# A change to a kernel

A Trainium2 kernel in Tile for eight cores. Each change is traced through the code before it is run; then its result is given, and at the end why.

## The inputs

From the reference program:

~~~python
kernel_name = 'mk_conv_seq_d1_conv_nchw256_70c581'
~~~

The reference program's inputs, by name, type and shape, before any split over the cores:

~~~text
x: bfloat16 [8, 256, 160, 160]
L0_conv_fusion_w: bfloat16 [256, 1024]
L0_conv_fusion_b: bfloat16 [256]
L0_conv_bn1_g: bfloat16 [256]
L0_conv_bn1_b: bfloat16 [256]
L0_conv_bn1_m: bfloat16 [256]
L0_conv_bn1_v: bfloat16 [256]
L0_conv_sa_w: bfloat16 [1, 2, 7, 7]
L0_conv_ca_w1: bfloat16 [16, 256]
L0_conv_ca_w2: bfloat16 [256, 16]
L0_conv_proj_w: bfloat16 [1024, 256]
L0_conv_proj_b: bfloat16 [1024]
L0_conv_bn2_g: bfloat16 [1024]
L0_conv_bn2_b: bfloat16 [1024]
L0_conv_bn2_m: bfloat16 [1024]
L0_conv_bn2_v: bfloat16 [1024]
~~~

## The kernel

This version passes the check below.

~~~python
import numpy as np
import concourse.bass as bass
from concourse import mybir
from concourse.expressions import smax, smin
from concourse.libnrt import (
    PhysicalAddress,
    get_dma_mask_from_physical,
    logical_to_physical_core_id,
)
BF = mybir.dt.bfloat16
F32 = mybir.dt.float32
ALU = mybir.AluOpType
ACTF = mybir.ActivationFunctionType
AX = mybir.AxisListType
POOL = mybir.EngineType.Pool
PE, DVE, ACT, SP = (mybir.EngineType.PE, mybir.EngineType.DVE, mybir.EngineType.Activation, mybir.EngineType.SP)
NIMG = 8
NB = 4
NX = 3
CRED = 2
EPS = 1e-5
def input_shard_spec():
    return {}
def kernel(tc, ins, outs):
    nc = tc.nc
    out = outs[0]
    x = ins["x"]
    pre = "L0_conv_"
    pid = nc.sync.partition_id()
    groups = [list(range(8))]
    table = np.zeros((8, 80, 16), np.float32)
    for r in range(8):
        for j in range(16):
            if 0 <= 10 * r - 3 + j < 80:
                table[r, :, j] = 1.0
    mask_d = nc.inline_tensor(table, name="rowmask")
    from contextlib import ExitStack
    with ExitStack() as es:
        cp = es.enter_context(tc.sbuf_pool(name="const", bufs=1))
        rp = es.enter_context(tc.sbuf_pool(name="recv", bufs=1))
        ps = es.enter_context(tc.psum_pool(name="ps", bufs=4))
        ps1 = es.enter_context(tc.psum_pool(name="ps1", bufs=1))
        wp = es.enter_context(tc.sbuf_pool(name="work", bufs=2, reuse_waits="tile"))
        w1p_ = es.enter_context(tc.sbuf_pool(name="work1", bufs=1, reuse_waits="tile"))
        recvs = [rp.tile([128, 7, 1600], BF, name=f"recv{i}") for i in range(NB)]
        ev_t = rp.tile([128, 8, 128], F32, name="ev")
        xms = [rp.tile([128, 2, 20, 160], BF, name=f"xm{i}") for i in range(NX)]
        xh = rp.tile([128, 2, 12, 160], BF, name="xh")
        cc = es.enter_context(tc.collective(
            replica_groups=groups, shared_outs=[r[:] for r in recvs + xms] + [ev_t[:], xh[:]],
            sems=2 * NB + 4 + NIMG))
        rs, cs = cc.sems[:NB], cc.sems[NB : 2 * NB]
        xs, xc = cc.sems[2 * NB : 2 * NB + 2], cc.sems[2 * NB + 2 : 2 * NB + 4]
        bs = cc.sems[2 * NB + 4 :]
        share = smin(smax(pid - 1, 0), 5)
        def xview(b):
            return x[b].rearrange("(t p) h w -> p t h w", p=128)
        def load_x(b):
            nc.sync.dma_start(out=xms[b % NX][:], in_=xview(b)[:, :, bass.ds(pid * 20, 20), :])
        def load_h(b):
            nc.sync.dma_start(out=xh[:, :, 0:6], in_=xview(b)[:, :, bass.ds(smax(pid * 20 - 6, 0), 6), :])
            nc.sync.dma_start(out=xh[:, :, 6:12], in_=xview(b)[:, :, bass.ds(smin(pid * 20 + 20, 154), 6), :])
        es_setup = ExitStack()
        sp = es_setup.enter_context(tc.sbuf_pool(name="setup", bufs=1))
        es_man = ExitStack()
        es.enter_context(tc.manual_schedule(engines={PE, DVE, ACT, SP}))
        fw = sp.tile([128, 2, 4, 256], BF, name="fw")
        nc.scalar.dma_start(out=fw[:], in_=ins[pre + "fusion_w"].rearrange("(o p) (s c) -> p o s c", p=128, s=4))
        bnr1 = sp.tile([10, 128], BF, name="bnr1")
        bnr2 = sp.tile([40, 128], BF, name="bnr2")
        for i, n in enumerate(["fusion_b", "bn1_g", "bn1_b", "bn1_m", "bn1_v"]):
            nc.sync.dma_start(out=bnr1[2 * i : 2 * i + 2, :], in_=ins[pre + n].rearrange("(k p) -> k p", p=128))
        load_x(0)
        load_h(0)
        mask = cp.tile([80, 16], F32, name="mask")
        nc.sync.dma_start(out=mask[:], in_=mask_d[bass.ds(pid, 1), :, :].rearrange("a p j -> (a p) j"))
        sawT = sp.tile([7, 14], BF, name="sawT")
        nc.gpsimd.dma_start(out=sawT[:], in_=ins[pre + "sa_w"].rearrange("a m y x -> x (a m y)"))
        w1 = sp.tile([16, 256], BF, name="w1")
        nc.gpsimd.dma_start(out=w1[:], in_=ins[pre + "ca_w1"][:, :])
        w2 = sp.tile([128, 2, 16], BF, name="w2")
        nc.gpsimd.dma_start(out=w2[:], in_=ins[pre + "ca_w2"].rearrange("(o p) k -> p o k", p=128))
        for i, n in enumerate(["proj_b", "bn2_g", "bn2_b", "bn2_m", "bn2_v"]):
            nc.gpsimd.dma_start(out=bnr2[8 * i : 8 * i + 8, :], in_=ins[pre + n].rearrange("(k p) -> k p", p=128))
        pw = sp.tile([128, 8, 256], BF, name="pw")
        nc.sync.dma_start(out=pw[:], in_=ins[pre + "proj_w"].rearrange("(k p) c -> p k c", p=128))
        load_x(1)
        ones_b = cp.tile([128, 128], BF, name="ones_b")
        nc.vector.memset(ones_b[:], 1.0)
        ones_f = sp.tile([128, 176], F32, name="ones_f")
        nc.vector.memset(ones_f[:], 1.0)
        sq0 = sp.tile([128, 1], F32, name="sq0")
        nc.scalar.sqrt(out=sq0[:], in_=ones_f[:, 0:1])
        id_f = cp.tile([128, 128], F32, name="id_f")
        nc.gpsimd.affine_select(out=id_f[:], in_=ones_f[:, :128], pattern=[[1, 128]], compare_op=ALU.is_equal,
                                fill=0.0, base=0, channel_multiplier=-1)
        id_b = cp.tile([128, 128], BF, name="id_b")
        nc.vector.tensor_copy(out=id_b[:], in_=id_f[:])
        idn_b = sp.tile([128, 128], BF, name="idn_b")
        nc.vector.tensor_scalar(out=idn_b[:], in0=id_f[:], scalar1=-1.0, scalar2=None, op0=ALU.mult)
        iw = sp.tile([7, 176], BF, name="iw")
        nc.gpsimd.affine_select(out=iw[:], in_=ones_f[0:7, :], pattern=[[1, 176]], compare_op=ALU.is_equal,
                                fill=0.0, base=-80, channel_multiplier=-1)
        mean_c = cp.tile([128, 1], BF, name="mean_c")
        nc.vector.memset(mean_c[:], 1.0 / 256.0)
        warm = ps.tile([128, 128], F32, name="warm", tag="mm")
        for _ in range(36):
            nc.tensor.matmul(warm[:], lhsT=ones_b[:], rhs=ones_b[:], start=True, stop=True)
        sign = [[1, 1, 1, 1], [1, 1, -1, -1], [1, -1, 1, -1], [1, -1, -1, 1]]
        wT = cp.tile([128, 4, 2, 256], BF, name="wT")
        for ph in range(4):
            pt = ps.tile([128, 2, 2, 128], F32, name="pt", tag="mm")
            for ct in range(2):
                for ot in range(2):
                    for s in range(4):
                        nc.tensor.matmul(pt[:, ct, ot, :], lhsT=fw[:, ot, s, ct * 128 : (ct + 1) * 128],
                                         rhs=(id_b if sign[ph][s] > 0 else idn_b)[:],
                                         start=(s == 0), stop=(s == 3))
            nc.vector.tensor_copy(out=wT[:, ph].rearrange("p t o -> p (t o)"), in_=pt[:].rearrange("p a b c -> p (a b c)"))
        sc1 = cp.tile([128, 2], F32, name="sc1")
        bi1 = cp.tile([128, 2], F32, name="bi1")
        sc2 = cp.tile([128, 8], F32, name="sc2")
        bi2 = cp.tile([128, 8], F32, name="bi2")
        def batchnorm(rows, n, sc, bi, half_bias):
            bnp = ps1.tile([128, 5 * n], BF, name="bnp", tag="sm")
            nc.tensor.transpose(bnp[:], rows[:], id_b[0 : 5 * n, 0 : 5 * n])
            vt = sp.tile([128, 5 * n], F32, name=f"vt{n}")
            nc.vector.tensor_copy(out=vt[:], in_=bnp[:])
            cb, g, be, m, v = [vt[:, i * n : (i + 1) * n] for i in range(5)]
            sd_ = sp.tile([128, n], F32, name=f"sd{n}")
            nc.vector.tensor_scalar(out=sd_[:], in0=v, scalar1=EPS, scalar2=None, op0=ALU.add)
            nc.scalar.sqrt(out=sd_[:], in_=sd_[:])
            t = sp.tile([128, n], F32, name=f"bt{n}")
            nc.vector.tensor_tensor(out=t[:], in0=cb, in1=m, op=ALU.subtract)
            nc.vector.reciprocal(out=sd_[:], in_=sd_[:])
            inv = sp.tile([128, n], F32, name=f"inv{n}")
            nc.vector.tensor_tensor(out=inv[:], in0=g, in1=sd_[:], op=ALU.mult)
            nc.vector.tensor_scalar(out=sc[:], in0=inv[:], scalar1=0.5, scalar2=None, op0=ALU.mult)
            nc.vector.tensor_tensor(out=t[:], in0=t[:], in1=inv[:], op=ALU.mult)
            nc.vector.tensor_tensor(out=t[:], in0=t[:], in1=be, op=ALU.add)
            nc.vector.tensor_scalar(out=bi[:], in0=t[:], scalar1=half_bias, scalar2=None, op0=ALU.mult)
        band = cp.tile([80, 14, 80], BF, name="band")
        def band_part(c0):
            n = min(32, 80 - c0)
            bp = ps.tile([80, 32, 14], F32, name="bp", tag="mm")
            for k in range(n):
                co = c0 + k
                nc.tensor.matmul(bp[:, k, :], lhsT=iw[:, 83 - co : 163 - co], rhs=sawT[:], start=True, stop=True)
            nc.scalar.copy(out=band[:, :, c0 : c0 + n], in_=bp[:, :n, :].rearrange("p c m -> p m c"))
        w1T = cp.tile([128, 2, 16], F32, name="w1T")
        w2T = cp.tile([16, 256], F32, name="w2T")
        pwT = cp.tile([128, 2, 1024], BF, name="pwT")
        def mlp_weights():
            w1p = ps1.tile([128, 2, 16], BF, name="w1p", tag="sm")
            for t in range(2):
                nc.tensor.transpose(w1p[:, t, :], w1[:, t * 128 : (t + 1) * 128], id_b[0:16, 0:16])
            nc.scalar.copy(out=w1T[:], in_=w1p[:])
            w2p = ps1.tile([16, 2, 128], BF, name="w2p", tag="sm")
            for t in range(2):
                nc.tensor.transpose(w2p[:, t, :], w2[:, t, :], id_b[:])
            nc.scalar.copy(out=w2T[:], in_=w2p[:].rearrange("k t o -> k (t o)"))
        def proj_weights(ct):
            pp = ps.tile([128, 1024], BF, name="pp", tag="mm")
            for k in range(8):
                nc.tensor.transpose(pp[:, k * 128 : (k + 1) * 128], pw[:, k, ct * 128 : (ct + 1) * 128], id_b[:])
            nc.scalar.copy(out=pwT[:, ct, :], in_=pp[:])
        fused_, fh_, fm_, so_, st_, mean_, mx_, sd_t, sts_, pws_, rt_ = ({} for _ in range(11))
        def conv1x1(n, which, ot):
            if n not in fused_:
                fused_[n] = w1p_.tile([128, 2, 10, 80], BF, name="fused")
                fh_[n] = w1p_.tile([128, 2, 6, 80], BF, name="fh")
                fm_[n] = w1p_.tile([128, 16, 80], BF, name="fm")
            src, r0, rows, dst, d0 = {"h": (xh, 0, 6, fh_[n], 0), 0: (xms[n % NX], 0, 5, fused_[n], 0),
                                      1: (xms[n % NX], 10, 5, fused_[n], 5)}[which]
            acc = ps.tile([128, rows, 80], F32, name="acc", tag="mm")
            for k in range(8):
                ph, ct = k // 2, k % 2
                dy, dx = ph // 2, ph % 2
                nc.tensor.matmul(
                    acc[:], lhsT=wT[:, ph, ct, ot * 128 : (ot + 1) * 128],
                    rhs=src[:, ct, r0 + dy : r0 + 2 * rows : 2, dx::2],
                    start=(k == 0), stop=(k == 7))
            nc.scalar.activation(out=dst[:, ot, d0 : d0 + rows, :], in_=acc[:], func=ACTF.Relu,
                                 scale=sc1[:, ot : ot + 1], bias=bi1[:, ot : ot + 1])
        def halves_max(n, which):
            for dst, src in {"h": ((slice(0, 3), fh_[n][:, :, 0:3]), (slice(13, 16), fh_[n][:, :, 3:6])),
                             0: ((slice(3, 8), fused_[n][:, :, 0:5]),), 1: ((slice(8, 13), fused_[n][:, :, 5:10]),)}[which]:
                nc.vector.tensor_tensor(out=fm_[n][:, dst, :], in0=src[:, 0], in1=src[:, 1], op=ALU.max)
        def row(n, j, ot):
            if j < 3:
                return fh_[n][:, ot, j, :]
            if j >= 13:
                return fh_[n][:, ot, j - 10, :]
            return fused_[n][:, ot, j - 3, :]
        def pool_rows(n, g):
            if g == 0:
                mean_[n] = ps1.tile([80, 16], F32, name="mean_p", tag="sm")
                mx_[n] = wp.tile([80, 16], F32, name="mx")
            for j in range(8 * g, 8 * g + 8):
                for ot in range(2):
                    nc.tensor.matmul(mean_[n][:, j : j + 1], lhsT=row(n, j, ot), rhs=mean_c[:],
                                     start=(ot == 0), stop=(ot == 1))
            tr = ps1.tile([80, 8, 128], BF, name="tr")
            for k in range(8):
                nc.tensor.transpose(tr[:, k, :], fm_[n][:, 8 * g + k, :], id_b[:])
            nc.vector.tensor_reduce(out=mx_[n][:, 8 * g : 8 * g + 8], in_=tr[:], axis=AX.X, op=ALU.max)
        def conv7(n):
            mp = wp.tile([80, 2, 16], BF, name="mp")
            nc.vector.tensor_tensor(out=mp[:, 0, :], in0=mean_[n][:], in1=mask[:], op=ALU.mult)
            nc.vector.tensor_tensor(out=mp[:, 1, :], in0=mx_[n][:], in1=mask[:], op=ALU.mult)
            cv = ps1.tile([80, 10], F32, name="cv", tag="sm")
            for i in range(14):
                nc.tensor.matmul(cv[:], lhsT=band[:, i, :], rhs=mp[:, i // 7, i % 7 : i % 7 + 10],
                                 start=(i == 0), stop=(i == 13))
            sg = wp.tile([80, 10], F32, name="sg")
            nc.scalar.activation(out=sg[:], in_=cv[:], func=ACTF.Sigmoid)
            sd = w1p_.tile([80, 10, 80], BF, name="sd")
            for c in range(2):
                nc.vector.tensor_tensor(out=sd[:, 5 * c : 5 * c + 5], in0=id_b[0:80, 0:80].unsqueeze(1).to_broadcast([80, 5, 80]),
                                        in1=sg[:, 5 * c : 5 * c + 5].unsqueeze(2).to_broadcast([80, 5, 80]), op=ALU.mult)
            sd_t[n] = sd
        def spatial(n):
            sb = ps1.tile([128, 2, 512], F32, name="sb", tag="pair")
            for c in range(2):
                nc.tensor.matmul(sb[:, c, 0:400], lhsT=ones_b[0:80, :], rhs=sd_t[n][:, 5 * c : 5 * c + 5, :], start=True, stop=True)
            so = wp.tile([128, 2, 800], BF, name="so")
            st = wp.tile([128, 4], F32, name="st")
            for ot in range(2):
                nc.vector.scalar_tensor_tensor(
                    out=so[:, ot].rearrange("p (a b) -> p a b", a=2),
                    in0=fused_[n][:, ot].rearrange("p (a r) w -> p a (r w)", a=2), scalar=1.0,
                    in1=sb[:, :, 0:400], op0=ALU.mult, op1=ALU.mult, accum_out=st[:, ot : ot + 1])
            hm = w1p_.tile([128, 2, 400], BF, name="hm")
            nc.vector.tensor_tensor(out=hm[:], in0=so[:, :, 0:400], in1=so[:, :, 400:800], op=ALU.max)
            nc.vector.tensor_reduce(out=st[:, 2:4], in_=hm[:], axis=AX.X, op=ALU.max)
            so_[n], st_[n] = so, st
        def stats0(n):
            stp = ps1.tile([4, 128], F32, name="stp", tag="sm")
            nc.tensor.transpose(stp[:], st_[n][:], id_f[:])
            stT = wp.tile([4, 128], F32, name="stT")
            nc.vector.tensor_copy(out=stT[:], in_=stp[:])
            sts_[n] = stT
        def stats1(n):
            p0 = 32 * (n % 4)
            ev = ev_t[p0 : p0 + 4]
            inc = cc.remote_dma_broadcast_einops(ev, sts_[n][:], remote_sem=bs[n], repeat="R p c -> S p R c")
            cc.wait_inc(bs[n], inc, acquire=[ev])
        def channel0(n):
            p0 = 32 * (n % 4)
            rt = ps.tile([128, 8, 4], F32, name="rt", tag="mm")
            for r in range(8):
                nc.tensor.transpose(rt[:, r, :], ev_t[p0 : p0 + 4, r, :], id_f[p0 : p0 + 4, p0 : p0 + 4])
            pv = wp.tile([128, 2, 2], F32, name="pv")
            nc.vector.tensor_reduce(out=pv[:, :, 0], in_=rt[:, :, 0:2].rearrange("p r k -> p k r"), axis=AX.X, op=ALU.add)
            nc.vector.tensor_reduce(out=pv[:, :, 1], in_=rt[:, :, 2:4].rearrange("p r k -> p k r"), axis=AX.X, op=ALU.max)
            nc.vector.tensor_scalar(out=pv[:, :, 0], in0=pv[:, :, 0], scalar1=1.0 / 6400.0, scalar2=None, op0=ALU.mult)
            rt_[n] = pv
        def channel1(n):
            pv = rt_[n]
            hpz = ps.tile([16, 2], F32, name="hpz", tag="mm")
            for t in range(2):
                nc.tensor.matmul(hpz[:], lhsT=w1T[:, t, :], rhs=pv[:, t, :], start=(t == 0), stop=(t == 1))
            hr = wp.tile([16, 2], F32, name="hr")
            hs = wp.tile([16, 1], F32, name="hs")
            nc.scalar.activation(out=hr[:], in_=hpz[:], func=ACTF.Relu, accum_out=hs[:])
            rt_[n] = hs
        def channel2(n):
            cm_p = ps.tile([128, 2], F32, name="cm_p", tag="mm")
            for t in range(2):
                nc.tensor.matmul(cm_p[:, t : t + 1], lhsT=w2T[:, t * 128 : (t + 1) * 128], rhs=rt_[n][:], start=True, stop=True)
            chm = wp.tile([128, 2], F32, name="chm")
            nc.scalar.activation(out=chm[:], in_=cm_p[:], func=ACTF.Sigmoid)
            w = wp.tile([128, 2, 1024], BF, name="pws")
            for t in range(2):
                nc.vector.tensor_scalar(out=w[:, t, :], in0=pwT[:, t, :], scalar1=chm[:, t : t + 1], scalar2=None, op0=ALU.mult)
            pws_[n] = w
        def to_rank0(arm):
            dst = logical_to_physical_core_id(arm.logical - arm.logical % 8)
            pa = PhysicalAddress.from_phys(dst)
            return dict(pid=pa.pnc, routing_id=pa.rid, dma_engine_mask=get_dma_mask_from_physical(arm.pa.phys, dst))
        def engines_from(arm, r):
            src = logical_to_physical_core_id(arm.logical - arm.logical % 8 + r)
            return bin(get_dma_mask_from_physical(src, arm.pa.phys)).count("1")
        def credit(sem, aps):
            sig = cc.remote_sem_update_broadcast(sem, release=aps)
            assert sig.ins.remote_sem_inc() == 8 * CRED
            cc.wait_inc(sem, CRED, acquire=aps)
        def send(q, mine):
            recv = recvs[q % NB]
            for arm in tc.SwitchCoreId([POOL], n=128):
                rank = arm.logical % 8
                if rank:
                    if q >= NB:
                        cc.wait_inc(cs[q % NB], CRED, block_collective=True)
                    cc.remote_dma(recv[:, rank - 1], mine, remote_sem=rs[q % NB], **to_rank0(arm))
                else:
                    if q >= NB:
                        credit(cs[q % NB], [recv[:]])
                    cc.wait_inc(rs[q % NB], sum(engines_from(arm, r) for r in range(1, 8)), acquire=[recv[:]])
        def load_next(m):
            fx = fxp.tile([128, 1, 10, 160], BF, name="fx")
            with tc.If(pid > 0):
                nc.sync.dma_start(out=fx[:], in_=xview(m)[:, bass.ds(share % 2, 1), bass.ds(share // 2 * 10, 10), :])
                load_h(m)
                load_x(m)
            fx_[m] = fx
        def forward(m):
            xm, fx = xms[m % NX], fx_[m]
            for arm in tc.SwitchCoreId([POOL], n=128):
                rank = arm.logical % 8
                if rank and rank < 7:
                    cc.wait_inc(xc[m % 2], CRED, block_collective=True)
                    t, r0 = (rank - 1) % 2, (rank - 1) // 2 * 10
                    o, i = (xm[:, t, r0 : r0 + 10, :], fx[:, 0]) if r0 < 20 else (xh[:, t, 6:12, :], fx[:, 0, 0:6])
                    cc.remote_dma(o, i, remote_sem=xs[m % 2], **to_rank0(arm))
                elif rank:
                    cc.wait_inc(xc[m % 2], CRED, acquire=[xm[:]])
                else:
                    credit(xc[m % 2], [xm[:], xh[:]])
                    cc.wait_inc(xs[m % 2], sum(engines_from(arm, r) for r in range(1, 7)), acquire=[xm[:], xh[:]])
        prs, obs, fx_ = {}, {}, {}
        def proj(b, u, s):
            c, t = u // 2, u % 2
            so, w = so_[b], pws_[b]
            if s == 0:
                prs[b, u] = wp.tile([128, 2, 2, 400], BF, name="pr")
            pr = prs[b, u]
            acc = ps.tile([128, 400], F32, name="acc", tag="mm")
            for ct in range(2):
                nc.tensor.matmul(acc[:], lhsT=w[:, ct, s * 256 + t * 128 : s * 256 + t * 128 + 128],
                                 rhs=so[:, ct, c * 400 : (c + 1) * 400], start=(ct == 0), stop=(ct == 1))
            k = s * 2 + t
            nc.scalar.activation(out=pr[:, s // 2, s % 2, :], in_=acc[:], func=ACTF.Relu,
                                 scale=sc2[:, k : k + 1], bias=bi2[:, k : k + 1])
        def idwt(b, u):
            c, t = u // 2, u % 2
            pr, m = prs[b, u], xms[b % NX]
            tu = w1p_.tile([128, 2, 2, 400], BF, name="tu")
            vv = w1p_.tile([128, 2, 2, 400], BF, name="vv")
            nc.vector.tensor_tensor(out=tu[:, 0], in0=pr[:, :, 0], in1=pr[:, :, 1], op=ALU.add)
            nc.vector.tensor_tensor(out=tu[:, 1], in0=pr[:, :, 0], in1=pr[:, :, 1], op=ALU.subtract)
            nc.vector.tensor_tensor(out=vv[:, :, 0], in0=tu[:, :, 0], in1=tu[:, :, 1], op=ALU.add)
            nc.vector.tensor_tensor(out=vv[:, :, 1], in0=tu[:, :, 0], in1=tu[:, :, 1], op=ALU.subtract)
            ob = op.tile([128, 1600], BF, name="obt")
            o4 = ob[:].rearrange("p (r y c z) -> p r y c z", r=5, y=2, z=2)
            x4 = m[:, t, 10 * c : 10 * c + 10, :].rearrange("p (r y) (c z) -> p r y c z", y=2, z=2)
            for dy in range(2):
                nc.vector.tensor_tensor(out=o4[:, :, dy], in0=vv[:, dy].rearrange("p z (r c) -> p r c z", r=5),
                                        in1=x4[:, :, dy], op=ALU.add)
            obs[b, u] = ob
        def emit(b, u):
            c, t = u // 2, u % 2
            q = b * 4 + u
            ob = obs[b, u]
            send(q, ob[:])
            ov = out[b, t * 128 : (t + 1) * 128].rearrange("p (r h y) w -> p r h (y w)", r=8, h=2)
            recv, last = recvs[q % NB], recvs[(q - 1) % NB]
            with tc.If(pid == 0):
                if q:
                    nc.sync.clobber_nop([nc.sync.lower_ap(last[:, 0:4])])
                nc.sync.dma_start(out=ov[:, 0, c], in_=ob[:])
                nc.sync.dma_start(out=ov[:, 1:5, c], in_=recv[:, 0:4])
                if q:
                    nc.sync.clobber_nop([nc.sync.lower_ap(last[:, 4:7])])
                nc.sync.dma_start(out=ov[:, 5:8, c], in_=recv[:, 4:7])
        def P(b, u):
            return [lambda s=s: proj(b, u, s) for s in range(4)]
        def A(n, *which):
            return [lambda w=w, ot=ot: conv1x1(n, w, ot) for w in which for ot in range(2)] if n < NIMG else []
        def F(n, f, *args):
            if n < NIMG:
                f(n, *args)
        def run(*streams):
            todo = [((i + 0.5) / len(s), k, f) for k, s in enumerate(streams) for i, f in enumerate(s)]
            for _, _, f in sorted(todo, key=lambda e: e[:2]):
                f()
        batchnorm(bnr1, 2, sc1, bi1, 1.0)
        sg0 = sp.tile([128, 1], F32, name="sg0")
        run(A(0, 0))
        halves_max(0, 0)
        run(A(0, "h"))
        halves_max(0, "h")
        load_h(1)
        batchnorm(bnr2, 8, sc2, bi2, 0.5)
        nc.scalar.activation(out=sg0[:], in_=ones_f[:, 0:1], func=ACTF.Sigmoid)
        pool_rows(0, 0)
        run(A(0, 1))
        halves_max(0, 1)
        for c0 in (0, 32, 64):
            band_part(c0)
        pool_rows(0, 1)
        mlp_weights()
        conv7(0)
        proj_weights(0)
        proj_weights(1)
        spatial(0)
        stats0(0)
        stats1(0)
        es_setup.close()
        op = es.enter_context(tc.sbuf_pool(name="ob", bufs=3, reuse_waits="tile"))
        fxp = es.enter_context(tc.sbuf_pool(name="fx", bufs=1, reuse_waits="tile"))
        run(A(1, "h"))
        load_h(2)
        load_x(2)
        run(A(1, 0)[:1])
        channel0(0)
        channel1(0)
        channel2(0)
        run(P(0, 0))
        run(A(1, 0)[1:])
        idwt(0, 0)
        emit(0, 0)
        run(P(0, 1), A(1, 1))
        halves_max(1, "h")
        halves_max(1, 0)
        idwt(0, 1)
        emit(0, 1)
        halves_max(1, 1)
        pool_rows(1, 0)
        pool_rows(1, 1)
        run(P(0, 2))
        conv7(1)
        idwt(0, 2)
        emit(0, 2)
        run(P(0, 3))
        spatial(1)
        stats0(1)
        idwt(0, 3)
        stats1(1)
        emit(0, 3)
        run(A(2, "h", 0, 1))
        for w in ("h", 0, 1):
            halves_max(2, w)
        pool_rows(2, 0)
        channel0(1)
        channel1(1)
        channel2(1)
        pool_rows(2, 1)
        conv7(2)
        for b in range(1, NIMG):
            n, m = b + 1, b + 2
            if m < NIMG:
                load_next(m)
            F(n, spatial)
            run(P(b, 0))
            F(n, stats0)
            idwt(b, 0)
            emit(b, 0)
            if m < NIMG:
                forward(m)
            F(n, stats1)
            run(P(b, 1))
            idwt(b, 1)
            emit(b, 1)
            run(P(b, 2), A(m, "h", 0))
            idwt(b, 2)
            emit(b, 2)
            F(m, halves_max, "h")
            F(m, halves_max, 0)
            F(m, pool_rows, 0)
            run(P(b, 3), A(m, 1))
            F(m, halves_max, 1)
            F(n, channel0)
            F(m, pool_rows, 1)
            F(n, channel1)
            F(n, channel2)
            idwt(b, 3)
            emit(b, 3)
            F(m, conv7)
~~~

## The check

Each version is built for the chip and then run in the instruction-level simulator with its race detector on. The run must end, and the outputs must be finite and agree with the reference within bounds. A version can fail by a data race, a semaphore race, a deadlock, NaN or inf, wrong values, a read of memory that it has not written, or a refusal by the build. The simulator fills memory that was never written with NaN and refuses most reads of bytes that still belong to an earlier tile. Tile gives a tile its slot at its first write; tiles of one tag take their slots in the order in which the code first writes them, while other ready work may be reordered; a deadlock over slots is found when the kernel is built. The race detector takes semaphore waits and drains, with what follows from them, as order. Queue order serves between TensorE's matmuls and transposes, except in the row-tile case below; on another engine it does not order a compute instruction's write after an earlier compute instruction's read, whatever the distance. It also counts as data races, when nothing orders them, two engines on one PSUM bank and 32-partition quadrant, reads included; two matmuls from different row tiles of one tiling mode into one bank and quadrant; and two Pool instructions in which different Q7 cores both read or both write the same 16 partitions, the cores being counted from each operand's start partition. A wait on an engine's compute instruction covers its earlier compute instructions. Most reads of SBUF or PSUM bytes last written under another tensor's name are refused, padding included.

## Change 1, to the kernel above

~~~diff
--- before.py
+++ after.py
@@ -57,6 +57,9 @@
             return x[b].rearrange("(t p) h w -> p t h w", p=128)
         def load_x(b):
             nc.sync.dma_start(out=xms[b % NX][:], in_=xview(b)[:, :, bass.ds(pid * 20, 20), :])
+        def load_x0():
+            for c in range(2):
+                nc.sync.dma_start(out=xms[0][:, :, 10 * c : 10 * c + 10], in_=xview(0)[:, :, bass.ds(pid * 20 + 10 * c, 10), :])
         def load_h(b):
             nc.sync.dma_start(out=xh[:, :, 0:6], in_=xview(b)[:, :, bass.ds(smax(pid * 20 - 6, 0), 6), :])
             nc.sync.dma_start(out=xh[:, :, 6:12], in_=xview(b)[:, :, bass.ds(smin(pid * 20 + 20, 154), 6), :])
@@ -64,13 +67,24 @@
         sp = es_setup.enter_context(tc.sbuf_pool(name="setup", bufs=1))
         es_man = ExitStack()
         es.enter_context(tc.manual_schedule(engines={PE, DVE, ACT, SP}))
+        ones_b = cp.tile([128, 128], BF, name="ones_b")
+        nc.vector.memset(ones_b[:], 1.0)
+        ones_f = sp.tile([128, 176], F32, name="ones_f")
+        nc.vector.memset(ones_f[:], 1.0)
+        sq0 = sp.tile([128, 1], F32, name="sq0")
+        id_f = cp.tile([128, 128], F32, name="id_f")
+        nc.gpsimd.affine_select(out=id_f[:], in_=ones_f[:, :128], pattern=[[1, 128]], compare_op=ALU.is_equal,
+                                fill=0.0, base=0, channel_multiplier=-1)
+        iw = sp.tile([7, 176], BF, name="iw")
+        nc.gpsimd.affine_select(out=iw[:], in_=ones_f[0:7, :], pattern=[[1, 176]], compare_op=ALU.is_equal,
+                                fill=0.0, base=-80, channel_multiplier=-1)
         fw = sp.tile([128, 2, 4, 256], BF, name="fw")
         nc.scalar.dma_start(out=fw[:], in_=ins[pre + "fusion_w"].rearrange("(o p) (s c) -> p o s c", p=128, s=4))
         bnr1 = sp.tile([10, 128], BF, name="bnr1")
         bnr2 = sp.tile([40, 128], BF, name="bnr2")
         for i, n in enumerate(["fusion_b", "bn1_g", "bn1_b", "bn1_m", "bn1_v"]):
-            nc.sync.dma_start(out=bnr1[2 * i : 2 * i + 2, :], in_=ins[pre + n].rearrange("(k p) -> k p", p=128))
-        load_x(0)
+            nc.scalar.dma_start(out=bnr1[2 * i : 2 * i + 2, :], in_=ins[pre + n].rearrange("(k p) -> k p", p=128))
+        load_x0()
         load_h(0)
         mask = cp.tile([80, 16], F32, name="mask")
         nc.sync.dma_start(out=mask[:], in_=mask_d[bass.ds(pid, 1), :, :].rearrange("a p j -> (a p) j"))
@@ -85,26 +99,15 @@
         pw = sp.tile([128, 8, 256], BF, name="pw")
         nc.sync.dma_start(out=pw[:], in_=ins[pre + "proj_w"].rearrange("(k p) c -> p k c", p=128))
         load_x(1)
-        ones_b = cp.tile([128, 128], BF, name="ones_b")
-        nc.vector.memset(ones_b[:], 1.0)
-        ones_f = sp.tile([128, 176], F32, name="ones_f")
-        nc.vector.memset(ones_f[:], 1.0)
-        sq0 = sp.tile([128, 1], F32, name="sq0")
         nc.scalar.sqrt(out=sq0[:], in_=ones_f[:, 0:1])
-        id_f = cp.tile([128, 128], F32, name="id_f")
-        nc.gpsimd.affine_select(out=id_f[:], in_=ones_f[:, :128], pattern=[[1, 128]], compare_op=ALU.is_equal,
-                                fill=0.0, base=0, channel_multiplier=-1)
         id_b = cp.tile([128, 128], BF, name="id_b")
         nc.vector.tensor_copy(out=id_b[:], in_=id_f[:])
         idn_b = sp.tile([128, 128], BF, name="idn_b")
         nc.vector.tensor_scalar(out=idn_b[:], in0=id_f[:], scalar1=-1.0, scalar2=None, op0=ALU.mult)
-        iw = sp.tile([7, 176], BF, name="iw")
-        nc.gpsimd.affine_select(out=iw[:], in_=ones_f[0:7, :], pattern=[[1, 176]], compare_op=ALU.is_equal,
-                                fill=0.0, base=-80, channel_multiplier=-1)
         mean_c = cp.tile([128, 1], BF, name="mean_c")
         nc.vector.memset(mean_c[:], 1.0 / 256.0)
         warm = ps.tile([128, 128], F32, name="warm", tag="mm")
-        for _ in range(36):
+        for _ in range(30):
             nc.tensor.matmul(warm[:], lhsT=ones_b[:], rhs=ones_b[:], start=True, stop=True)
         sign = [[1, 1, 1, 1], [1, 1, -1, -1], [1, -1, 1, -1], [1, -1, -1, 1]]
         wT = cp.tile([128, 4, 2, 256], BF, name="wT")
@@ -164,7 +167,7 @@
             for k in range(8):
                 nc.tensor.transpose(pp[:, k * 128 : (k + 1) * 128], pw[:, k, ct * 128 : (ct + 1) * 128], id_b[:])
             nc.scalar.copy(out=pwT[:, ct, :], in_=pp[:])
-        fused_, fh_, fm_, so_, st_, mean_, mx_, sd_t, sts_, pws_, rt_ = ({} for _ in range(11))
+        fused_, fh_, fm_, so_, st_, mean_, mx_, sd_t, sts_, pws_, rt_, sg_ = ({} for _ in range(12))
         def conv1x1(n, which, ot):
             if n not in fused_:
                 fused_[n] = w1p_.tile([128, 2, 10, 80], BF, name="fused")
@@ -214,6 +217,9 @@
                                  start=(i == 0), stop=(i == 13))
             sg = wp.tile([80, 10], F32, name="sg")
             nc.scalar.activation(out=sg[:], in_=cv[:], func=ACTF.Sigmoid)
+            sg_[n] = sg
+        def spread(n):
+            sg = sg_[n]
             sd = w1p_.tile([80, 10, 80], BF, name="sd")
             for c in range(2):
                 nc.vector.tensor_tensor(out=sd[:, 5 * c : 5 * c + 5], in0=id_b[0:80, 0:80].unsqueeze(1).to_broadcast([80, 5, 80]),
@@ -308,14 +314,16 @@
             xm, fx = xms[m % NX], fx_[m]
             for arm in tc.SwitchCoreId([POOL], n=128):
                 rank = arm.logical % 8
-                if rank and rank < 7:
+                if rank:
                     cc.wait_inc(xc[m % 2], CRED, block_collective=True)
                     t, r0 = (rank - 1) % 2, (rank - 1) // 2 * 10
                     o, i = (xm[:, t, r0 : r0 + 10, :], fx[:, 0]) if r0 < 20 else (xh[:, t, 6:12, :], fx[:, 0, 0:6])
-                    cc.remote_dma(o, i, remote_sem=xs[m % 2], **to_rank0(arm))
-                elif rank:
-                    cc.wait_inc(xc[m % 2], CRED, acquire=[xm[:]])
-                else:
+                    if rank < 7:
+                        cc.remote_dma(o, i, remote_sem=xs[m % 2], **to_rank0(arm))
+        def invite(m):
+            xm = xms[m % NX]
+            for arm in tc.SwitchCoreId([POOL], n=128):
+                if arm.logical % 8 == 0:
                     credit(xc[m % 2], [xm[:], xh[:]])
                     cc.wait_inc(xs[m % 2], sum(engines_from(arm, r) for r in range(1, 7)), acquire=[xm[:], xh[:]])
         prs, obs, fx_ = {}, {}, {}
@@ -378,20 +386,22 @@
         sg0 = sp.tile([128, 1], F32, name="sg0")
         run(A(0, 0))
         halves_max(0, 0)
+        band_part(0)
+        run(A(0, 1))
+        halves_max(0, 1)
         run(A(0, "h"))
         halves_max(0, "h")
         load_h(1)
+        pool_rows(0, 0)
+        band_part(32)
+        pool_rows(0, 1)
+        band_part(64)
         batchnorm(bnr2, 8, sc2, bi2, 0.5)
         nc.scalar.activation(out=sg0[:], in_=ones_f[:, 0:1], func=ACTF.Sigmoid)
-        pool_rows(0, 0)
-        run(A(0, 1))
-        halves_max(0, 1)
-        for c0 in (0, 32, 64):
-            band_part(c0)
-        pool_rows(0, 1)
+        conv7(0)
         mlp_weights()
-        conv7(0)
         proj_weights(0)
+        spread(0)
         proj_weights(1)
         spatial(0)
         stats0(0)
@@ -402,68 +412,59 @@
         run(A(1, "h"))
         load_h(2)
         load_x(2)
-        run(A(1, 0)[:1])
+        halves_max(1, "h")
         channel0(0)
         channel1(0)
         channel2(0)
         run(P(0, 0))
-        run(A(1, 0)[1:])
+        run(A(1, 0, 1))
+        halves_max(1, 0)
+        halves_max(1, 1)
         idwt(0, 0)
         emit(0, 0)
-        run(P(0, 1), A(1, 1))
-        halves_max(1, "h")
-        halves_max(1, 0)
+        pool_rows(1, 0)
+        pool_rows(1, 1)
+        run(P(0, 1))
+        conv7(1)
         idwt(0, 1)
         emit(0, 1)
-        halves_max(1, 1)
-        pool_rows(1, 0)
-        pool_rows(1, 1)
-        run(P(0, 2))
-        conv7(1)
-        idwt(0, 2)
-        emit(0, 2)
-        run(P(0, 3))
+        spread(1)
         spatial(1)
         stats0(1)
-        idwt(0, 3)
         stats1(1)
-        emit(0, 3)
-        run(A(2, "h", 0, 1))
-        for w in ("h", 0, 1):
-            halves_max(2, w)
-        pool_rows(2, 0)
-        channel0(1)
-        channel1(1)
-        channel2(1)
-        pool_rows(2, 1)
-        conv7(2)
-        for b in range(1, NIMG):
+        for b in range(NIMG):
             n, m = b + 1, b + 2
-            if m < NIMG:
-                load_next(m)
-            F(n, spatial)
-            run(P(b, 0))
-            F(n, stats0)
-            idwt(b, 0)
-            emit(b, 0)
-            if m < NIMG:
-                forward(m)
-            F(n, stats1)
-            run(P(b, 1))
-            idwt(b, 1)
-            emit(b, 1)
-            run(P(b, 2), A(m, "h", 0))
+            if b:
+                if 2 < m < NIMG:
+                    load_next(m)
+                run(P(b, 0))
+                F(n, spread)
+                idwt(b, 0)
+                emit(b, 0)
+                if 2 < m < NIMG:
+                    forward(m)
+                F(n, spatial)
+                F(n, stats0)
+                F(n, stats1)
+                run(P(b, 1))
+                idwt(b, 1)
+                emit(b, 1)
+            run(P(b, 2))
+            run(A(m, "h", 0))
             idwt(b, 2)
             emit(b, 2)
             F(m, halves_max, "h")
             F(m, halves_max, 0)
             F(m, pool_rows, 0)
-            run(P(b, 3), A(m, 1))
+            run(P(b, 3))
+            run(A(m, 1))
             F(m, halves_max, 1)
             F(n, channel0)
             F(m, pool_rows, 1)
             F(n, channel1)
             F(n, channel2)
+            F(m, conv7)
             idwt(b, 3)
             emit(b, 3)
-            F(m, conv7)
+            if 2 < m + 1 < NIMG:
+                invite(m + 1)
~~~

### Trace

1. The diff, hunk by hunk.
 - `load_x0` loads `xms[0]` as two row halves (rows 0-9, 10-19) instead of one DMA.
 - `ones_b`, `ones_f`, `id_f`, `iw` and the declaration of `sq0` move ahead of the loads; the five `bnr1` loads move from the sync to the scalar queue; `load_x(0)` becomes `load_x0()`.
 - The old definitions go; `warm` runs 30 matmuls instead of 36, tag "mm".
 - A dict `sg_` is added (12 dicts).
 - `conv7` is cut after the sigmoid; `spread` builds `sd`.
 - `forward` loses its rank-0 arm; rank 7 now waits with `block_collective`; `invite` takes the rank-0 credit and the `xs` wait.
 - The start-up order of `band_part`, `pool_rows`, `batchnorm(bnr2, ...)`, `conv7(0)`, `mlp_weights` and `spread(0)` changes; tags "sm", "mm", "tr".
 - Image 0's tail joins the main loop; `load_next`/`forward` run for m of 3 to 7; `invite(m + 1)` closes a trip.

2. `load_x0`: c=0 writes `[:, :, 0:10]` from row pid*20, c=1 writes `[:, :, 10:20]` from pid*20+10. The union is the old 20 rows, under the name `xms[0]`. `conv1x1(0, 0, ot)` reads at most row 9 and `conv1x1(0, 1, ot)` rows 10 to 19. Complete.

3. Moved constants: does anything read them before a write? `ones_f` is memset before both `affine_select` calls; `id_b` is copied from `id_f` after its `affine_select`; `nc.scalar.sqrt` reads `ones_f` after its memset too. `bnr1` rows 0-9 are still written by five DMAs, now from ACT, a queue that may issue plain DMAs. The `warm` count changes no value. These close on the writing lines.

4. `spread`: `sg_[n] = sg` is set in `conv7(n)`. For n=0 the order is `conv7(0)`, `spread(0)`, `spatial(0)`; for n=1 likewise; for n=2, `conv7(2)` runs in trip b=0 and `spread(2)` in trip 1, before `spatial(2)`. Tag "sg" has two slots. No missing key and no stale tile.

5. Tag "sm" in `ps1`, which has `bufs=1`: one slot shared by `bnp`, `mean_p`, `w1p`, `w2p`, `cv` and `stp`. Order of first writes in the old code: bnp(2), bnp(8), mean_p(0), w1p, w2p, cv, stp. In the new code: bnp(2) from `batchnorm(bnr1, ...)`, then mean_p(0) from `pool_rows(0, 0)`, then bnp(8) from `batchnorm(bnr2, ...)`, then cv from `conv7(0)`, then w1p, w2p, stp. The new pair to test is mean_p(0) followed by bnp(8).

6. Who releases mean_p(0)? Its writers are the matmuls `nc.tensor.matmul(mean_[n][:, j : j + 1], ...)` in both `pool_rows` calls, and its reader is the line `nc.vector.tensor_tensor(out=mp[:, 0, :], in0=mean_[n][:], in1=mask[:], op=ALU.mult)` in `conv7(0)`. That is a DVE instruction, and `conv7(0)` is called after `batchnorm(bnr2, 8, sc2, bi2, 0.5)`.

7. Who consumes bnp(8)? PE writes it by `nc.tensor.transpose(bnp[:], rows[:], ...)`, and DVE reads it at once by `nc.vector.tensor_copy(out=vt[:], in_=bnp[:])`. The setup sits under `tc.manual_schedule(engines={PE, DVE, ACT, SP})`, so DVE keeps the written order: vt copy, the rest of the batch norm, the sigmoid on ACT, then the `mp` product of `conv7(0)`. Does a cycle arise?
 - The PE transpose into bnp(8) waits for the slot, which needs the `mp` product's read of mean_p(0).
 - The `mp` product stands behind the vt copy on DVE.
 - The vt copy waits for the PE transpose.
 The three wait on each other. No other slot exists: `bufs=1`, and the other psum tags cannot lend one. With `ps` taking four banks, "sm" one, "tr" one and "pair" two, all 8 banks are taken anyway.

8. Why did the old order with mean_p followed by w1p not close the same ring? There w1p's transpose also waited for the `mp` product, but the reader of w1p is `nc.scalar.copy`, on ACT. Between `mean_p`'s first write and the `mp` product the DVE stream held only `halves_max` and the reduces of `pool_rows`, none needing "sm" or w1p. So DVE reached `mp` freely. In the new order the intervening consumer is on DVE itself, so that way out is gone.

9. The other "sm" pairs: cv follows bnp(8), whose reader precedes it on DVE; w1p follows cv, read by the ACT sigmoid, which is placed ahead of the ACT copy of w1p; stp is read by DVE with nothing behind it needed. In image 1, mean_p(1) then cv(1) holds: the `mp` product precedes cv's use.

10. `invite`, briefly. At the end of trip 0, rank 0 credits `xc[1]` and then executes `cc.wait_inc(xs[1], ...)` in a Pool arm. Ranks 1 to 6 raise `xs[1]` only in `forward(3)`, trip 1, after `emit(1, 0)`. There `send` with q=4 first does `cc.wait_inc(cs[0], CRED, block_collective=True)`, and rank 0 gives that credit in its own q=4 `send`, written after `invite(3)`. With the Pool stream run in written order, rank 0 waits for `xs[1]` while the others wait for `cs[0]`: a second ring, across cores. On rank 0 `invite(3)` is ready after `idwt(0, 3)` and the q=4 send only after `idwt(1, 0)`, so nothing favours a swap.

11. Data hazards of `invite`: `credit(..., [xm[:], xh[:]])` for image b+3 stands after `idwt(b, 3)`, the last reader of `xms[b % 3]`, and after `A(b+2, "h")`, the last reader of `xh`. No early overwrite appears.

12. Weighing: the slot ring of step 7 does not depend on timing, as PE and DVE keep written order and "sm" has one slot; it is met when the kernel is built, before any run. The ring of step 10 would come later and is of the same kind. No value fault or race precedes them. The forecast is a deadlock over the "sm" slot between `bnp` of the second batch norm and `mean_p` of image 0.

Verdict before the run: it deadlocks (chance of passing: 3 in 100).

### Result

The version deadlocked.

~~~text
concourse.bass_interp.DeadlockException: Deadlock detected!
Tile bnp_514 (needed by I-515, InstMatmult from kernel.py::129) is waiting for a slot of tag 'sm' of pool 'ps1' (bufs=1); all of that tag's slots are held by mean_p_408.
If the tiles on a line above must be live at the same time, raise bufs= for their tag or give some of them another tag.
Core 0, ins I-517, InstTensorCopy from kernel.py::131 deadlocked waiting for instruction I-515, InstMatmult from kernel.py::129 to complete in instruction I-517
Core 0, ins I-519, InstTensorScalarPtr from kernel.py::134 deadlocked waiting for instruction I-517, InstTensorCopy from kernel.py::131 to complete in instruction I-519
Core 0, ins I-520, InstActivation from kernel.py::135 deadlocked waiting for instruction I-519, InstTensorScalarPtr from kernel.py::134 to complete in instruction I-520
Core 0, ins I-522, InstTensorTensor from kernel.py::137 deadlocked waiting for instruction I-517, InstTensorCopy from kernel.py::131 to complete in instruction I-522
Core 0, ins I-522, InstTensorTensor from kernel.py::137 deadlocked waiting for instruction I-519, InstTensorScalarPtr from kernel.py::134 to start in instruction I-522
Core 0, ins I-523, InstReciprocal from kernel.py::138 deadlocked waiting for instruction I-520, InstActivation from kernel.py::135 to complete in instruction I-523
Core 0, ins I-523, InstReciprocal from kernel.py::138 deadlocked waiting for instruction I-522, InstTensorTensor from kernel.py::137 to start in instruction I-523
Core 0, ins I-525, InstTensorTensor from kernel.py::140 deadlocked waiting for instruction I-523, InstReciprocal from kernel.py::138 to complete in instruction I-525
Core 0, ins I-525, InstTensorTensor from kernel.py::140 deadlocked waiting for instruction I-517, InstTensorCopy from kernel.py::131 to complete in instruction I-525
Core 0, ins I-526, InstTensorScalarPtr from kernel.py::141
~~~

## Trying a fix

Step 7 already found this ring. I-515 is its PE transpose into bnp_514, mean_p_408 is the tile of image 0 that holds the one "sm" slot, and I-517 is the vt copy on DVE. The cut list below it is the rest of `batchnorm(bnr2, 8, sc2, bi2, 0.5)` waiting in turn.

~~~diff
--- before.py
+++ after.py
@@ -393,9 +393,9 @@
         halves_max(0, "h")
         load_h(1)
+        batchnorm(bnr2, 8, sc2, bi2, 0.5)
         pool_rows(0, 0)
         band_part(32)
         pool_rows(0, 1)
         band_part(64)
-        batchnorm(bnr2, 8, sc2, bi2, 0.5)
         nc.scalar.activation(out=sg0[:], in_=ones_f[:, 0:1], func=ACTF.Sigmoid)
         conv7(0)
~~~

With the second batch norm before `pool_rows(0, 0)`, "sm" goes from `bnp` to `mean_p` only after the `vt` copy, and `mean_p` to `cv` only after the `mp` product, each already ahead on DVE. No tile or byte is added. The main remaining risk is `invite`: its rank-0 arm alone announces `xc`, so the join pads the other ranks while the real credit still arrives, which may be a semaphore race that the build failure hid. Chance of passing: 50 in 100.

The patched version failed with a semaphore race.

~~~text
concourse.bass_interp.WorkerRaceCondition: Worker process crashed during simulation: 2 (exit code 1), 3 (exit code 1), 7 (exit code 1)
Worker 2 raised bass_rust.SemaphoreRace: core 0 (I-1606) increments semaphore 112:collective_11_88 from 2 to 4 and is ordered neither after SP (I-29699)'s wait for it >= 2 nor after Pool (I-15162) (incremented it to 2), which that wait counted: on hardware it may land first and be what that wait saw instead.
(The other workers' errors are in this exception's `raised`, and on stderr.)
~~~

### A second try, on top of the first

The build now passes, so the slot fault of the first try is gone; a semaphore race that it hid now shows. The message puts core 0's increment from 2 to 4 beside Pool I-15162's increment to 2 and SP I-29699's wait for 2 in worker 2. Semaphore 112 is likely one of `xc`: only the rank-0 arm of `invite` announces CRED = 2 there, so the join pads the other ranks by 2, and core 0's credit adds the real 2. A dependent such as `load_next` can wait for 2 and be served by either. `forward` then announces 2 more. Every rank can announce the real credit once, in `invite`, where it is sent. The `xs` wait belongs in `forward` again, behind `load_next`, whose writes rank 0 skips.

~~~diff
--- before.py
+++ after.py
@@ -316,9 +316,10 @@
                 rank = arm.logical % 8
                 if rank:
-                    cc.wait_inc(xc[m % 2], CRED, block_collective=True)
                     t, r0 = (rank - 1) % 2, (rank - 1) // 2 * 10
                     o, i = (xm[:, t, r0 : r0 + 10, :], fx[:, 0]) if r0 < 20 else (xh[:, t, 6:12, :], fx[:, 0, 0:6])
                     if rank < 7:
                         cc.remote_dma(o, i, remote_sem=xs[m % 2], **to_rank0(arm))
+                else:
+                    cc.wait_inc(xs[m % 2], sum(engines_from(arm, r) for r in range(1, 7)), acquire=[xm[:], xh[:]])
         def invite(m):
             xm = xms[m % NX]
@@ -326,5 +327,6 @@
                 if arm.logical % 8 == 0:
                     credit(xc[m % 2], [xm[:], xh[:]])
-                    cc.wait_inc(xs[m % 2], sum(engines_from(arm, r) for r in range(1, 7)), acquire=[xm[:], xh[:]])
+                else:
+                    cc.wait_inc(xc[m % 2], CRED, block_collective=True)
         prs, obs, fx_ = {}, {}, {}
         def proj(b, u, s):
~~~

All eight arms of `invite` now announce CRED, matched by the real increment, so no join pads `xc`. The blocking wait stands ahead of the sends in `forward`, and rank 0 still gives its credit a trip early. Only rank 0 receives `xs`, so its padding elsewhere meets no remote increment. The risk is the earlier Pool wait on ranks 1 to 7: rank 0's credit needs only their earlier sends, so no ring is seen. Another hidden ordering fault stays possible. Chance of passing: 76 in 100.

The patched version passed the check.

The run confirms both cures for the check, though not on a chip: the slot ring and the semaphore race are gone. It does not test moving the `xs` wait alone. On ranks 1 to 7 the blocking `xc` wait now also holds the send of `emit(b, 0)`, which stood ahead of that wait before. "A trip early" is less than a whole trip: `invite(m + 1)` ends one trip, and `forward` follows `emit(b, 0)` in the next.

## Why change 1 failed

The rule that decides the build failure is in the code and the message: a slot of a one-slot tag stays taken until its tile's last reader is done. Before the change the second `batchnorm` stood before `pool_rows(0, 0)`, so `vt` had been copied before `mean_p` took the slot.

The second fault has its own rule: a wait for at least a count must not be reachable through a local pad while a real remote increment can still arrive, ordered neither after the wait nor after the pad. Before the change every arm of `forward` announced CRED on `xc`, so no pad stood in for the credit.

On a chip. The build stops while the instructions are being ordered, so no program exists and nothing reaches a chip.

The trace in hindsight. Step 7 decided the build failure, and the first message confirms it.

Step 10 is false: "rank 0 waits for `xs[1]` while the others wait for `cs[0]`". `cc.wait_inc(xs[m % 2], ..., acquire=[xm[:], xh[:]])` lacks `block_collective=True`, so it only declares the count and holds neither Pool nor the q=4 credit. Later accesses of `xm` and `xh` wait for that count. Step 12 repeats it with "The ring of step 10 would come later".

What came later was a semaphore race. Steps 10 and 11 looked at `invite` for a ring and for early overwrites, but did not count what each arm announces on `xc`. The patched version passed with the count made equal in all arms.

To carry over. When a reorder puts another tile of a one-slot tag between a tile's first write and its last read, check whether that last read waits, by data or by the order of an in-order engine, for the newcomer's first write or for anything that waits for it. Here the newcomer's reader stood ahead of that last read on DVE. When there is such a path, the two wait on each other. When a remote credit is moved to another switch and an arm there announces it, also check that every arm there that receives it announces it.
